# A change to a kernel

A Trainium2 kernel in raw Bass. Each change is traced through the code before it is run; then its result is given, and at the end why.

## The inputs

From the reference program:

~~~python
kernel_name = 'mk_sandwich_d1_jaxref_r4_2db92d'
_drawn_inputs = setup_inputs
def setup_inputs(seed: int=0):
    np.random.seed(seed)
    _w = jnp.asarray
    def _L0_attn_setup():
        import jax, jax.numpy as jnp
        import numpy as np
        DIM = 256
        EPS = 1e-05
        def _layernorm(x, w, b):
            mu = jnp.mean(x, axis=-1, keepdims=True)
            var = jnp.mean(jnp.square(x - mu), axis=-1, keepdims=True)
            return (x - mu) * jax.lax.rsqrt(var + EPS) * w + b
        key = jax.random.key(seed)
        ks = jax.random.split(key, 7)
        C = DIM
        x = jax.random.normal(ks[0], (4, 1024, C), dtype=jnp.float32)
        norm_w = jnp.ones((C,), dtype=jnp.float32)
        norm_b = jnp.zeros((C,), dtype=jnp.float32)
        s = 1.0 / np.sqrt(C)
        qkv_w = jax.random.uniform(ks[1], (3 * C, C), dtype=jnp.float32, minval=-s, maxval=s)
        qkv_b = jax.random.uniform(ks[2], (3 * C,), dtype=jnp.float32, minval=-s, maxval=s)
        proj_w = jax.random.uniform(ks[3], (C, C), dtype=jnp.float32, minval=-s, maxval=s)
        proj_b = jax.random.uniform(ks[4], (C,), dtype=jnp.float32, minval=-s, maxval=s)
        return {'x': x, 'norm_w': norm_w, 'norm_b': norm_b, 'qkv_w': qkv_w, 'qkv_b': qkv_b, 'proj_w': proj_w, 'proj_b': proj_b}
    _L0_attn_in = _L0_attn_setup()
    def _L0_ffn_setup():
        import jax, jax.numpy as jnp
        import numpy as np
        B, M, D = (4, 512, 256)
        N, P = (64, 32)
        key = jax.random.key(seed)
        k1, k2, k3, k4 = jax.random.split(key, 4)
        x = jax.random.normal(k1, (B, M, D), dtype=jnp.float32)
        phi = jax.random.normal(k2, (D, N, P), dtype=jnp.float32) * (1.0 / np.sqrt(D))
        W = jax.random.normal(k3, (N, D, D), dtype=jnp.float32) * (1.0 / np.sqrt(D))
        b = jax.random.normal(k4, (N, D), dtype=jnp.float32) * 0.01
        return {'x': x, 'phi': phi, 'W': W, 'b': b}
    _L0_ffn_in = _L0_ffn_setup()
    _d = {'L0_attn_x': _L0_attn_in['x'], 'L0_attn_norm_w': _L0_attn_in['norm_w'], 'L0_attn_norm_b': _L0_attn_in['norm_b'], 'L0_attn_qkv_w': _L0_attn_in['qkv_w'], 'L0_attn_qkv_b': _L0_attn_in['qkv_b'], 'L0_attn_proj_w': _L0_attn_in['proj_w'], 'L0_attn_proj_b': _L0_attn_in['proj_b'], 'L0_ffn_phi': _L0_ffn_in['phi'], 'L0_ffn_W': _L0_ffn_in['W'], 'L0_ffn_b': _L0_ffn_in['b']}
    _x0 = _d['L0_attn_x']
    _d['L0_attn_x'] = jax.random.normal(jax.random.fold_in(jax.random.key(seed), 1), (2, 2048, 256), dtype=_x0.dtype)
    del _x0
    return _d
def setup_inputs(seed=0):
    import zlib
    import numpy as np
    out = dict(_drawn_inputs(seed))
    spreads = {'L0_attn_norm_w': (1.0, 0.2), 'L0_attn_norm_b': (0.0, 0.1)}
    factors = {'L0_attn_proj_b': 8.0, 'L0_ffn_b': 8.0}
    for name, (base, spread) in spreads.items():
        noise = np.random.default_rng([zlib.crc32(name.encode()), seed]).standard_normal(out[name].shape)
        drawn = base * np.exp(spread * noise) if base else spread * noise
        out[name] = jnp.asarray(drawn.astype(out[name].dtype))
    for name, factor in factors.items():
        out[name] = (out[name] * factor).astype(out[name].dtype)
    return out
~~~

## The kernel

This version passes the check below. Parts that the changes do not touch are left out, as marked.

~~~python
import math
from contextlib import ExitStack
import concourse.bass as bass
from concourse import mybir
F32 = mybir.dt.float32
F16 = mybir.dt.float16
I32 = mybir.dt.int32
ALU = mybir.AluOpType
ACT = mybir.ActivationFunctionType
AX_X = mybir.AxisListType.X
AX_XY = mybir.AxisListType.XY
P = 128
EPS = 1e-5
X_SCALE = 2.0 ** 10
S_SCALE = 2.0 ** 12
# ... lines 16 to 21 stand in the diff
    def take(self, words, dtype=F32, rows=P):
        assert self.at + words <= self.words, (self.at, words, self.words)
        view = self.tensor[0:rows, self.at:self.at + words]
        self.at += words
        return view if dtype == F32 else view.bitcast(dtype)
PASSED = []
def wait_apart(eng, sem, value):
    eng.wait_ge(sem, value)
    eng.sem_inc(PASSED[0], 1)
class Count:
    def __init__(self, eng, sem):
        self.eng, self.sem, self.base, self.n = eng, sem, 0, 0
    def add(self, ins):
        ins.then_inc(self.sem, 1)
        self.n += 1
        return ins
    def wait(self):
        self.eng.wait_ge(self.sem, self.base + self.n)
    def wait_apart(self):
        wait_apart(self.eng, self.sem, self.base + self.n)
    def enter(self, i, per):
        self.outer = (self.base, self.n, per)
        self.base, self.n = self.base + self.n + i * per, 0
    def leave(self, turns):
# ... lines 46 to 48 left out
def build(nc, x, norm_w, norm_b, qkv_w, qkv_b, proj_wT, proj_b, phi, ffn_w, ffn_bT, out):
    B, T, C = x.shape
    N, D, _ = ffn_w.shape
    NP = phi.shape[1] * phi.shape[2]
    Q = phi.shape[2]
    NJ = T // P
    K = C // P
# ... lines 56 to 59 left out
    EP = P // Q
# ... lines 61 to 68 left out
    b_dram = nc.dram_tensor("expert_bias", [N, Q, D], F32, kind="Internal").ap()
    b_v = b_dram.rearrange("(t n) q e -> t (n q) e", n=EP)
    d_dram = nc.dram_tensor("logit_difference", [NJ, P, GJ, NP // EP], F32, kind="Internal").ap()
    with ExitStack() as ctx:
        def sb(name, shape, dt=F32):
            return ctx.enter_context(nc.sbuf_tensor(name, shape, dt))
        def sem(name):
            return ctx.enter_context(nc.semaphore(name))
# ... lines 77 to 80 left out
        ones16 = sb("ones16", [P, Q], F16)
# ... lines 82 to 90 left out
        A_sb = r_3[:, 0:1024].rearrange("p (b k c) -> p b k c", b=B, k=K)
        xbuf = r_3[:, 1024:2048].rearrange("p (i c) -> p i c", i=4)
        Wx = r_3[:, :].rearrange("p (n k e) -> p n k e", n=EP, k=K)
        ident = r_4[:, 0:P]
        bT = r_4[:, P:2 * P].rearrange("p (k n) -> p k n", k=K)
        byx = r_4[:, :].rearrange("p (w c) -> p w c", w=2)
        xx16 = xx[:, :, :, :].bitcast(F16)
        xxT = xx16.rearrange("p w j (h k t) -> p w j h k t", h=2, k=K)
        x3n = r_xn[:, 0:B * NJ * C].bitcast(F16).rearrange("p (b j h c) -> p b j h c", b=B, j=NJ, h=2)
        xy = r_y[:, :].rearrange("p (b j c) -> p b j c", b=B, j=NJ)
        yf = r_y[:, :].rearrange("p (b t c) -> p b t c", b=B, t=NT)
        yl0 = r_y[:, :].bitcast(F16).rearrange("p (b t h c) -> p b t h c", b=B, t=NT, h=2)[:, :, :, 0, :]
        yh0 = r_1[:, 4096:6160].bitcast(F16).rearrange("p (b t c) -> p b t c", b=B, t=NT // 2)
        yhl1 = r_xn[:, 4096:8208].bitcast(F16).rearrange("p (b t c) -> p b t c", b=B, t=NT // 2)
        def yh(b, t):
            return yh0[:, b, t, 0:C + 1] if t < NT // 2 else yhl1[:, b, t - NT // 2, 0:C + 1]
        def yl(b, t):
            return yl0[:, b, t] if t < NT // 2 else yhl1[:, b, t - NT // 2, YC:YC + C]
        a = Arena(r_xn, B * NJ * C + 16)
        w_raw = a.take(KS * C).rearrange("p (s c) -> p s c", s=KS)
        w_aug = a.take(KS * C).rearrange("p (s c) -> p s c", s=KS)
        wbc = a.take(C)
        bbc = a.take(C)
        a.at = NJ * C
        wpT = a.take(K * C).rearrange("p (k c) -> p k c", k=K)
        G = a.take(K * C).rearrange("p (k c) -> p k c", k=K)
# ... lines 117 to 125 stand in the diff
        a = Arena(r_2, 6656)
        Wt = a.take(4096).rearrange("p (w n k e) -> p w n k e", w=2, n=EP, k=K)
        xd = a.take(GJ * C).rearrange("p (j c) -> p j c", j=GJ)
        a = Arena(r_1, 6144)
        tF = a.take(1024).rearrange("p (w n) -> p w n", w=2)
        thl = a.take(1024, F16).rearrange("p (w h n) -> p w h n", w=2, h=2)
        dS = a.take(1024).rearrange("p (w n) -> p w n", w=2)
        yabs = a.take(1024).rearrange("p (w n) -> p w n", w=2)
        xsum = r_3[:, 1024:2048].rearrange("p (b m) -> p b m", b=B)
        a = Arena(r_2, 6656)
        a.take(4096)
        slT = a.take(2048).rearrange("p (k n b q) -> p k n b q", k=K, n=TB * EP, b=B)
        by = a.take(512).rearrange("p (w c) -> p w c", w=2)
        b_rows = by[0:N, 0]
        a = Arena(r_1, 6144)
        E1 = a.take(2048)
        ET1 = a.take(2048)
        E0 = r_xn[:, 0:2048]
        eT1 = r_xn[:, 2048:4096].bitcast(F16).rearrange("p (h t m) -> p h t m", h=2, t=NT)
        xdw = xx[:, 1].rearrange("p j c -> p (j c)")
        dB = xdw[:, 0:2048]
        ET0 = xdw[:, 2048:4096]
        Wz = xdw[:, 2048:4096].rearrange("p (n k e) -> p n k e", n=EP, k=K)
# ... lines 149 to 160 left out
        wm, pbm = sm.take(K), sm.take(2)
# ... lines 162 to 181 left out
        m1 = sm.take(8).rearrange("p (w g) -> p w g", w=2)
        ebias = sm.take(8).rearrange("p (w g) -> p w g", w=2)
        topT, top4 = sm.take(32), sm.take(EP + 1)
        mvC = sm.take(4).rearrange("p (w s) -> p w s", w=2)
        tl = sm.take(16).rearrange("p (w s) -> p w s", w=2)
        te = sm.take(6).rearrange("p (w s) -> p w s", w=2)
        ident16 = mvx.rearrange("p b j s -> p (b j s)").bitcast(F16)
        phw = phs[:, :, :, :].rearrange("p h k (q n m) -> p h k q n m", q=EP, n=NB)
        psL = ctx.enter_context(nc.psum_tensor("psL", [P, 2048], F32))
        psM = ctx.enter_context(nc.psum_tensor("psM", [P, 2048], F32))
        bk = [psM[:, i * 512:(i + 1) * 512] for i in range(4)]
        par_loaded, rows_loaded = sem("par_loaded"), sem("rows_loaded")
        x_loaded = [sem(f"x_loaded{g}") for g in range(XG + 1)]
        phi_loaded = sem("phi_loaded")
        W_loaded = [sem(f"W_loaded{i}") for i in range(2)]
        pool_const = sem("pool_const")
        PASSED[:] = [sem("passed")]
        dve_own, pool_own = sem("dve_own"), sem("pool_own")
        wprime_ready = sem("wprime_ready")
        wprod_done, wprod_evac = sem("wprod_done"), sem("wprod_evac")
        stats_x, n1_ready, r0_ready = sem("stats_x"), sem("n1_ready"), sem("r0_ready")
        ones_ready, xh_ready, xh_used = sem("ones_ready"), sem("xh_ready"), sem("xh_used")
        xT_evac = sem("xT_evac")
# ... lines 205 to 211 stand in the diff
        ry_ready, mv2_ready, r3_ready = sem("ry_ready"), sem("mv2_ready"), sem("r3_ready")
        x3_ready, x3h_ready, x3l_ready = sem("x3_ready"), sem("x3h_ready"), sem("x3l_ready")
        xd_ready, xdh_ready, xdl_ready = sem("xd_ready"), sem("xdh_ready"), sem("xdl_ready")
        xd_turned, ident16_ready, x1_turned, x1_copied = (
            sem("xd_turned"), sem("ident16_ready"), sem("x1_turned"), sem("x1_copied"))
        xs_done, xs_copied, xhalf_done, xhalf_ready = (
            sem("xs_done"), sem("xs_copied"), sem("xhalf_done"), sem("xhalf_ready"))
        d_done, t_ready, d_copied, s_split, slots_used = (
            sem("d_done"), sem("t_ready"), sem("d_copied"), sem("s_split"), sem("slots_used"))
        d_stored = [sem(f"d_stored{i}") for i in range(2)]
        slots_evac, slots_evac_act = sem("slots_evac"), sem("slots_evac_act")
        yp_done, y_out, ymx_ready = sem("yp_done"), sem("y_out"), sem("ymx_ready")
        brow_done, brow_ready, b_stored = sem("brow_done"), sem("brow_ready"), sem("b_stored")
        b_loaded = [sem(f"b_loaded{i}") for i in range(2)]
        W2_loaded, W3_loaded, b23_loaded = sem("W2_loaded"), sem("W3_loaded"), sem("b23_loaded")
        ysum_ready, scale_ready, all_scales = sem("ysum_ready"), sem("scale_ready"), sem("all_scales")
        rstd_ready = sem("rstd_ready")
        phi_max, phi_row, phi_top, phi_spread, phi_scale = (
            sem("phi_max"), sem("phi_row"), sem("phi_top"), sem("phi_spread"), sem("phi_scale"))
        yh_ready, yl_ready = sem("yh_ready"), sem("yl_ready")
        fold_const, zcol_ready = sem("fold_const"), sem("zcol_ready")
        usum_ready = sem("usum_ready")
        el1_pool, yl_pool, stats_read = sem("el1_pool"), sem("yl_pool"), sem("stats_read")
# ... lines 235 to 259 left out
        def logits_at(j):
            return psM if isinstance(j, int) and j == 0 else psL
        psL_ = [psL[:, i * 512:(i + 1) * 512] for i in range(4)]
# ... lines 263 to 273 left out
        def _(sp):
# ... lines 275 to 289 left out
            def store_d(nb, j):
                sp.wait_ge(d_copied, nb * NJ + (j + 3))
                for g in range(GJ):
                    sp.dma_start(d_dram[j, :, g, bass.ds(nb * P, P)].rearrange("(q r) m -> r q m", q=EP),
                                 dS[g * Q:(g + 1) * Q, j % 2, :].rearrange("r (q m) -> r q m", q=EP)).then_inc(d_stored[j % 2], 16)
# ... lines 295 to 340 left out
                wait_apart(sp, m0_masked, j)
                load_x1(j)
                load_d(j)
            sp.wait_ge(x1_copied, NJ // 2)
            load_x1(2)
            sp.wait_ge(m0_masked, 2)
            load_d(2)
            store(1, 0, 1)
            with sp.Fori(3, NJ) as j:
                loads(j)
                store(0, j - 3, 2 * j - 4)
                store(1, j - 2, 2 * j - 3)
            store(0, NJ - 3, 2 * NJ - 4)
            store(1, NJ - 2, 2 * NJ - 3)
            store(0, NJ - 2, 2 * NJ - 2)
            for b in (1, 0):
                sp.wait_ge(last_ready, 2 - b)
                sp.dma_start(out_v[:, b, NJ - 1, :], last_fo[:, 1 - b, :]).then_inc(out_stored[1 - b], 16)
            for i in range(2):
                sp.wait_ge(out_stored[i], 16 * (NJ + 1))
        @block.gpsimd
        def _(pool):
            own = Count(pool, pool_own)
            pool.sem_inc(fin_ready, 2)
# ... lines 365 to 378 stand in the diff
                own.wait()
                for q in range(EP):
                    own.add(nc.gpsimd.affine_select(out=w_fold[:, :].rearrange("p (q r) -> p q r", q=EP),
                                                    in_=w_fold[:, :].rearrange("p (q r) -> p q r", q=EP),
                                                    compare_op=ALU.not_equal, fill=1.0, base=-Q * q,
                                                    pattern=[[0, EP], [-1, Q]], channel_multiplier=1))
                    own.wait()
                    own.add(nc.gpsimd.memset(fmask[q * Q:(q + 1) * Q, q, :], 1.0))
                    own.wait()
                pool.sem_inc(fold_const, 1)
            def rsqrt(o, v):
                n = v.shape[1]
                return nc.gpsimd.tensor_tensor(o, v, epst[:, 0:1].broadcast_to([P, n]), ALU.pow)
            def x_terms(g):
                b, j, n = X_GROUPS[g]
                tn = slice(j, j + n)
                e2, nm = ve[:, g % 2 * 8:g % 2 * 8 + n], ve[:, g % 2 * 8 + GJ:g % 2 * 8 + GJ + n]
                pool.wait_ge(stats_x, g + 1)
                if g >= 2:
                    pool.wait_ge(n1_ready, g - 1)
                own.add(nc.gpsimd.tensor_scalar(e2, mvx[:, b, tn, 1], 1.0 + EPS, EPS * EPS, ALU.mult, ALU.add))
                own.wait()
                own.add(rsqrt(r1[:, b, tn], e2))
                own.add(nc.gpsimd.tensor_scalar(nm, mvx[:, b, tn, 0], -1.0, 0.0, ALU.mult, ALU.add))
                own.wait()
                nc.gpsimd.tensor_tensor(n1[:, b, tn], nm, r1[:, b, tn], ALU.mult).then_inc(n1_ready, 1)
            def residual_terms(b):
# ... lines 406 to 410 left out
                own.wait()
                own.add(rsqrt(r0[:, b], e1))
                own.wait()
# ... lines 414 to 419 left out
            nc.gpsimd.tensor_scalar(ident16, ident, 1.0, 0.0, ALU.mult, ALU.add).then_inc(ident16_ready, 1)
            fold_weights()
            def y_terms(b, p):
# ... lines 423 to 429 left out
                own.wait()
                rsqrt(ry[:, b, t2], e).then_inc(ry_ready, 1)
            def x3_terms(b, p):
# ... lines 433 to 441 left out
                own.wait()
                own.add(rsqrt(r3[:, b, t2], e))
                own.wait()
                nc.gpsimd.tensor_tensor(n3[:, b, t2], nm, r3[:, b, t2], ALU.mult).then_inc(r3_ready, 1)
            def x3_lo(b, p):
                t2 = slice(2 * p, 2 * p + 2)
                pool.wait_ge(x3h_ready, X_AT[b, p] + 1)
                nc.gpsimd.tensor_tensor(x3n[:, b, t2, 1, :], xy[:, b, t2, :], x3n[:, b, t2, 0, :],
                                        ALU.subtract).then_inc(x3l_ready, 1)
# ... lines 451 to 463 left out
            def lo_second(j):
                pool.wait_ge(eh_ready[0], 2 * j + 2)
                nc.gpsimd.tensor_tensor(eT0[:, 1, 8:16, :].rearrange("p t m -> p (t m)"), ET0[:, 1024:2048],
                                        eT0[:, 0, 8:16, :].rearrange("p t m -> p (t m)"), ALU.subtract).then_inc(el_pool, 1)
# ... lines 468 to 471 left out
            def finish(b, j, seq, n):
# ... lines 473 to 476 left out
                own.wait()
                own.add(rsqrt(t[:, 5:6], t[:, 4:5]))
                own.wait()
                own.add(nc.gpsimd.tensor_tensor(t[:, 6:7], t[:, 5:6], t[:, 2:3], ALU.mult))
                own.wait()
# ... lines 482 to 484 left out
                own.wait()
# ... lines 486 to 489 left out
            def last_rsqrt(b):
# ... lines 491 to 494 left out
                own.wait()
                rsqrt(te[:, w, 2:3], te[:, w, 1:2]).then_inc(rstd_ready, 1)
            for h in range(2):
                pool.wait_ge(eh_ready[1], 1 + h)
                t8 = slice(8 * h, 8 * h + 8)
                nc.gpsimd.tensor_tensor(eT1[:, 1, t8, :].rearrange("p t m -> p (t m)"), ET1[:, 1024 * h:1024 * h + 1024],
                                        eT1[:, 0, t8, :].rearrange("p t m -> p (t m)"), ALU.subtract).then_inc(el1_pool, 1)
# ... lines 502 to 504 left out
            own.wait()
            for i in range(2):
                pool.wait_ge(yh_ready, 7 + i)
                if i:
                    pool.wait_ge(ys_ready, 1)
                nc.gpsimd.tensor_tensor(yhl1[:, 0, 4 * i:4 * i + 4, YC:YC + C], ys[:, i], yhl1[:, 0, 4 * i:4 * i + 4, 0:C],
                                        ALU.subtract).then_inc(yl_pool, 1)
            lo_second(0)
            mean(1, 0)
            lo_second(1)
            finish(1, 0, 0, 0)
            mean(0, 1)
            finish(0, 0, 1, 0)
            def comb_pool(j):
                mean(1, 2 * j)
                finish(1, j, 2 * j, j)
                mean(0, 2 * j + 1)
                lo_second(j + 1)
            with pool.Fori(1, NJ - 2) as j:
                own.enter(j - 1, 10)
                comb_pool(j)
                finish(0, j, 2 * j + 1, j)
                own.leave(NJ - 3)
            comb_pool(NJ - 2)
            last_rsqrt(1)
            finish(0, NJ - 2, 2 * NJ - 3, NJ - 2)
# ... lines 531 to 537 stand in the diff
            def copy(o, i, scale=1.0):
                return nc.scalar.activation(o, i, ACT.Copy, scale=scale)
            def bias_rows():
                act.wait_ge(brow_done, 1)
                copy(b_rows, bk[1][0:N, 0:C]).then_inc(brow_ready, 1)
                act.wait_ge(brow_ready, 1)
                act.dma_start(b_dram, b_rows.unsqueeze(1).broadcast_to([N, Q, C])).then_inc(b_stored, 16)
            def xhat(t):
                b, j = t // NJ, t % NJ
                act.wait_ge(n1_ready, GROUP_OF[b, j] + 1)
                if t >= 4:
                    act.wait_ge(xh_used, t - 3)
                nc.scalar.activation(xbuf[:, t % 4, 0:C - 1], xres[:, b, j, 0:C - 1], ACT.Identity,
                                     bias=n1[:, b, j:j + 1], scale=r1[:, b, j:j + 1]).then_inc(xh_ready, 1)
            def xT_copy(p):
                b, j = 2 * p // NJ, 2 * p % NJ
                act.wait_ge(xh_used, 2 * p + 2)
                copy(xx[:, 1 - b, j:j + 2], bk[2 + p % 2][:, :].rearrange("p (j c) -> p j c", j=2)).then_inc(xT_evac, 1)
            def weights_copy():
                act.wait_ge(wprod_done, 1)
                copy(G, bk[0][:, :].rearrange("p (k c) -> p k c", k=K)).then_inc(wprod_evac, 1)
                act.wait_ge(wprod_done, 2)
                copy(U, bk[1][:, :].rearrange("p (k c) -> p k c", k=K)).then_inc(wprod_evac, 1)
            def S_copy(b):
                act.wait_ge(xh_used, NJ * (b + 1))
                copy(S_sb[:, b, 1, P:], psL[:, (2 * b + 1) * 512:(2 * b + 1) * 512 + P]).then_inc(S_evac, 1)
                copy(S_sb[:, b, 0, :], psL[:, 2 * b * 512:2 * b * 512 + C]).then_inc(S_evac, 1)
            def T_copy(b):
                o = (2 * b + 1) * 512 + C
                act.wait_ge(T_done, b + 1)
                copy(S_sb[:, b, 1, 0:P], psL[:, o:o + P]).then_inc(T_evac, 1)
            def R_copy(b):
                act.wait_ge(R_done, b + 1)
                copy(R[:, b], psL[:, 2 * b * 512:(2 * b + 1) * 512].rearrange("p (k c) -> p k c", k=K)).then_inc(R_evac, 1)
            def A_copy(b):
                act.wait_ge(A_done, b + 1)
                copy(A_sb[:, b], psL[:, (2 * b + 1) * 512:(2 * b + 2) * 512].rearrange("p (k c) -> p k c", k=K),
                     scale=1.0 / math.sqrt(C)).then_inc(A_evac, 1)
# ... lines 576 to 682 left out
            def slots_out_act(i):
                act.wait_ge(slots_used, NB * NJ + 2)
                k, b = i // 2, i % 2
                nc.scalar.activation(slT[:, k, :, b, :], psL[:, i * 512:(i + 1) * 512].rearrange("p (n q) -> p n q", q=Q),
# ... lines 687 to 798 left out
        def _(dve):
# ... lines 800 to 808 left out
            V.memset(xbuf[:, :, C - 1:C], 1.0).then_inc(ones_ready, 1)
            def stats(g):
                b, j, n = X_GROUPS[g]
                dve.wait_ge(x_loaded[g], 16)
                if g >= 2:
                    dve.wait_ge(stats_x, g - 1)
                for i in range(n):
                    own.add(V.bn_stats(stat[:, g % 2, i, :], xres[:, b, j + i, :]))
                own.wait()
                for i in range(n):
                    ins = V.bn_aggr(mvx[:, b, j + i, :], stat[:, g % 2, i, :])
                ins.then_inc(stats_x, 1)
            def bias_columns():
                for s in range(KS):
                    own.add(V.tensor_tensor_reduce(junk[:, s, :], w_raw[:, s, :], bbc, 1.0, 0.0, ALU.mult, ALU.add,
                                                   bcol[:, s:s + 1]))
            def weight_scale():
                dve.wait_ge(par_loaded, 16 * N_PAR)
                own.add(V.tensor_tensor(w_aug, w_raw, wbc.unsqueeze(1).broadcast_to([P, KS, C]), ALU.mult))
            def centre_projection():
                own.add(V.tensor_reduce(wm, wpT, AX_X, ALU.add))
                own.wait()
                own.add(V.tensor_scalar(wm, wm, 1.0 / C, None, ALU.mult))
                own.wait()
# ... lines 833 to 843 stand in the diff
                                        w_aug[:, :, C - 1:C].broadcast_to([P, KS, C - 1]), ALU.subtract))
                own.wait()
                V.tensor_tensor(w_aug[:, :, C - 1], bcol, qbc, ALU.add).then_inc(wprime_ready, 1)
            stats(0)
            stats(1)
            stats(2)
            stats(3)
            stats(4)
            proj_bias()
            weight_scale()
            stats(5)
            bias_columns()
            primed_weights()
            centre_projection()
            stats(6)
            stats(7)
            stats(8)
            def pow2_scale(i, top, least, done):
                c = slice(i, i + 1)
                own.add(V.tensor_scalar(gm[:, c], top, least, None, ALU.max))
                own.wait()
                own.add(V.tensor_scalar(gm[:, c].bitcast(I32), gm[:, c].bitcast(I32), 0x7F800000, None, ALU.bitwise_and))
                own.wait()
                own.add(V.tensor_scalar(isg[:, c], gm[:, c], 2.0 ** -TOP_EXP, None, ALU.mult))
                own.wait()
                V.reciprocal(sg[:, c], isg[:, c]).then_inc(done, 1)
# ... lines 870 to 875 stand in the diff
            pow2_scale(0, bk[0][:, C:C + 1], 2.0 ** -100, phi_scale)
            dve.wait_ge(phi_scale, 1)
            own.add(V.tensor_scalar(kap[:, 0:1], isg[:, 0:1], 1.0 / X_SCALE, None, ALU.mult))
            own.add(V.tensor_scalar(kap[:, 1:2], isg[:, 0:1], -1.0 / X_SCALE, None, ALU.mult))
            own.add(V.tensor_scalar(khalf, isg[:, 0:1], 0.5 / X_SCALE, None, ALU.mult))
            def phi_quadrants(k):
                for q in range(EP):
                    yield phf[:, k].rearrange("p (t q c) -> p q t c", q=EP, c=Q)[:, q], slice(512 * q, 512 * q + 512)
            for k in range(K):
                for src, c in phi_quadrants(k):
                    own.add(V.tensor_scalar(phs[:, 0, k, c].rearrange("p (t c) -> p t c", c=Q), src, sg[:, 0:1], None, ALU.mult))
            own.wait()
            for k in range(K):
                for src, c in phi_quadrants(k):
                    ins = V.scalar_tensor_tensor(phs[:, 1, k, c].rearrange("p (t c) -> p t c", c=Q), src, sg[:, 0:1],
                                                 phs[:, 0, k, c].rearrange("p (t c) -> p t c", c=Q), ALU.mult, ALU.subtract)
            ins.then_inc(phi_split, 1)
            def add_x(b, p):
                i = Y_AT[b, p]
                bank = H_BANKS[i][:, :].rearrange("p (j c) -> p j c", j=2)
                if i == 0:
                    dve.wait_ge(r0_ready, 2)
                dve.wait_ge(y_done, i + 1)
                for t in range(2):
                    V.scalar_tensor_tensor(xy[:, b, 2 * p + t, :], xres[:, b, 2 * p + t, :], r0[:, b, 2 * p + t:2 * p + t + 1],
                                           bank[:, t], ALU.mult, ALU.add).then_inc(y_added, 1)
            def split(nb, j):
# ... lines 903 to 905 left out
                own.wait()
                V.scalar_tensor_tensor(thl[:, j % 2, 1], tF[:, j % 2], S_SCALE, thl[:, j % 2, 0],
                                       ALU.mult, ALU.subtract).then_inc(s_split, 1)
            def residual(b, p):
                dve.wait_ge(ry_ready, Y_AT[b, p] + 1)
                for t in (2 * p, 2 * p + 1):
                    own.add(V.scalar_tensor_tensor(xres[:, b, t, :], xy[:, b, t, :], ry[:, b, t:t + 1],
                                                   xres[:, b, t, :], ALU.mult, ALU.add))
            def stats_x2(b, p):
                i = X_AT[b, p]
                own.wait()
                if i >= 2:
                    dve.wait_ge(mv2_ready, i - 1)
                for t in range(2):
                    own.add(V.bn_stats(stat[:, i % 2, t, :], xres[:, b, 2 * p + t, :]))
                own.wait()
                for t in range(2):
                    ins = V.bn_aggr(mv2[:, b, 2 * p + t, :], stat[:, i % 2, t, :])
                ins.then_inc(mv2_ready, 1)
            def xd_diff(p):
                t2, o2 = slice(2 * p, 2 * p + 2), slice(2 * (p % 2), 2 * (p % 2) + 2)
                dve.wait_ge(x3_ready, max(X_AT[0, p], X_AT[1, p]) + 1)
                if p >= 2:
                    dve.wait_ge(xd_turned, p - 1)
                V.tensor_tensor(xd[:, o2], xy[:, 0, t2, :], xy[:, 1, t2, :], ALU.subtract).then_inc(xd_ready, 1)
            def xd_lo(p):
                dve.wait_ge(xdh_ready, p + 1)
                V.tensor_tensor(xxT[:, 1, 2 * p:2 * p + 2, 1].rearrange("p j k t -> p j (k t)"),
                                bk[3][:, :].rearrange("p (j c) -> p j c", j=2),
# ... lines 935 to 941 stand in the diff
            xd_lo(1); split(0, 1); stats_x2(0, 3); residual(1, 3); split(0, 2); xd_diff(2)
            stats_x2(1, 3); residual(0, 4); xd_lo(2); split(0, 3); residual(0, 5); xd_diff(3)
            split(0, 4); stats_x2(0, 4); residual(1, 4); xd_lo(3); split(0, 5); stats_x2(1, 4)
            add_x(0, 7); stats_x2(0, 5); split(0, 6); residual(1, 5); xd_diff(4); stats_x2(1, 5)
            add_x(1, 6); residual(0, 6); xd_lo(4); split(0, 7); residual(0, 7); xd_diff(5)
            stats_x2(0, 6); split(0, 8); residual(1, 6); xd_lo(5); stats_x2(1, 6); add_x(1, 7)
            split(0, 9); stats_x2(0, 7); xd_diff(6); split(0, 10); residual(1, 7); xd_lo(6)
            stats_x2(1, 7); split(0, 11); split(0, 12); xd_diff(7); split(0, 13); xd_lo(7)
            split(0, 14); split(0, 15)
            def block_dve(nb, last):
                for j in range(1, NJ):
                    split(nb, j)
                    if j % 4 == 2:
                        y_bias((nb - 1) * TB + j // 4, j // 4, bk[2 + j // 4 % 2], by[:, j // 4 % 2],
                               b_loaded[j // 4 % 2], (nb - 1) * (8 * TB) + (16 * (j // 8) + 16))
                    if last and j == 1:
                        top_of(0)
                    if last and j == 4:
                        top_scale(0, bk[3][:, 0:EP])
                    if last and j in (6, 8, 10, 12):
                        y_lo((j - 6) // 2)
                if not last:
                    split(nb + 1, 0)
                    slots_out(nb, range(2 * K))
            def top_of(g):
                dve.wait_ge(ysum_ready, 8 * g + 10)
                own.add(V.tensor_reduce(pm[:, 1 + g:2 + g], ymx[:, 8 * g:8 * g + 8], AX_X, ALU.max))
                own.wait()
                own.add(V.transpose(topT, pm[:, 1 + g:2 + g].broadcast_to([P, Q])))
                own.wait()
                own.add(V.tensor_reduce(top4[:, EP:EP + 1], topT, AX_X, ALU.max))
                own.wait()
                V.tensor_scalar(top4[:, 0:EP], fmask[:, :, 0], top4[:, EP:EP + 1], None, ALU.mult).then_inc(top_masked, 1)
            def top_scale(g, folded):
                dve.wait_ge(top_folded, 1 + g)
                own.add(V.tensor_reduce(top4[:, EP:EP + 1], folded, AX_X, ALU.max))
                own.wait()
                pow2_scale(1 + g, top4[:, EP:EP + 1], gm[:, 1:2] if g else 2.0 ** -100, scale_ready)
            def slots_out(nb, halves, first=False):
# ... lines 981 to 983 left out
                for i in halves:
                    k, b = i // 2, i % 2
                    V.tensor_scalar(slT[:, k, :, b, :],
                                    psL[:, i * 512:(i + 1) * 512].rearrange("p (n q) -> p n q", q=Q),
                                    (0.5 - b) / (X_SCALE * S_SCALE), xhalf[:, i:i + 1],
                                    ALU.mult, ALU.add).then_inc(slots_evac, 1)
            def y_bias(i, q, bank, rows, loaded, value):
                dve.wait_ge(yp_done, i + 1)
                wait_apart(dve, loaded, value)
                V.tensor_tensor(yf[:, :, bass.ds(i, 1), :].rearrange("p b t c -> p b (t c)"),
                                bank.rearrange("p (b c) -> p b c", b=B),
                                rows.unsqueeze(1).broadcast_to([P, B, C]), ALU.add).then_inc(y_out, 1)
# ... lines 996 to 1000 left out
            def y_lo(i):
# ... lines 1002 to 1004 left out
                if i < 4:
                    V.scalar_tensor_tensor(yl0[:, b, t4], yf[:, b, t4, :], sg[:, 1:2], yh0[:, b, t4, 0:C],
                                           ALU.mult, ALU.subtract).then_inc(yl_ready, 1)
                else:
                    u4 = slice(4 * h - 8, 4 * h - 4)
                    V.scalar_tensor_tensor(yhl1[:, b, u4, YC:YC + C], yf[:, b, t4, :], sg[:, 2:3], yhl1[:, b, u4, 0:C],
                                           ALU.mult, ALU.subtract).then_inc(yl_ready, 1)
# ... lines 1012 to 1018 left out
            def lo(b, j, half):
                dve.wait_ge(eh_ready[b], 2 * j + 1 + half)
                V.tensor_tensor(eT[b][:, 1, 8 * half:8 * half + 8, :].rearrange("p t m -> p (t m)"),
                                ET[b][:, 1024 * half:1024 * half + 1024],
                                eT[b][:, 0, 8 * half:8 * half + 8, :].rearrange("p t m -> p (t m)"),
                                ALU.subtract).then_inc(el_ready[b], 1)
            def turn(b, j, half):
                dve.wait_ge(E_ready[b], 4 * j + 2 * half + 2)
                g2 = slice(2 * half, 2 * half + 2)
                V.transpose(ET[b].rearrange("p (t g r) -> p g t r", g=GJ, r=Q)[:, g2],
                            E[b].rearrange("p (g t c) -> p g t c", g=GJ, c=Q)[:, g2]).then_inc(ET_ready[b], 1)
# ... lines 1030 to 1038 left out
            def l_max(j, g):
                dve.wait_ge(l_done, 4 * j + g + 1)
                own.add(V.tensor_reduce(lmax[:, 0, g:g + 1], logits_at(j)[:, 512 * g:512 * g + 512], AX_X, ALU.max))
# ... lines 1042 to 1044 left out
            def mask1():
                own.wait()
# ... lines 1047 to 1054 left out
            def exp_bias(w, j, bank, folded, done):
                dve.wait_ge(folded, j + 1)
                own.add(V.tensor_reduce(m1[:, w], bank.rearrange("p (q g) -> p g q", q=EP), AX_X, ALU.max))
                own.wait()
# ... lines 1059 to 1094 left out
            def all_scale():
                dve.wait_ge(scale_ready, 2)
                own.add(V.tensor_tensor(rho, isg[:, 1:2], sg[:, 2:3], ALU.mult))
                V.tensor_scalar(epsc, sg[:, 2:3], math.sqrt(EPS), 2.0 ** 37, ALU.mult, ALU.min).then_inc(all_scales, 1)
            def first_tail(b):
# ... lines 1100 to 1102 left out
                own.wait()
# ... lines 1104 to 1151 left out
            def last_out(b):
                w = 1 - b
                dve.wait_ge(rstd_ready, 1 + w)
                own.add(V.tensor_scalar(last_u[:, w, :], bk[3 - b][:, 0:C], mvC[:, w, 0:1], te[:, w, 2:3], ALU.subtract, ALU.mult))
                own.wait()
# ... lines 1157 to 1171 left out
        def _(pe):
            mm = nc.tensor.matmul
            pe.sem_inc(slots_used, 2)
            pe.wait_ge(pool_const, 1)
            def bias_rows():
                pe.wait_ge(rows_loaded, 32)
                for k in range(K):
                    ins = mm(bk[1][0:N, k * P:(k + 1) * P], bT[:, k, :], ident[:, :], start=True, stop=True)
                ins.then_inc(brow_done, 1)
            def weight_products():
                pe.wait_ge(wprime_ready, 1)
                wq, wk, wv = w_aug[:, 0:K], w_aug[:, K:2 * K], w_aug[:, 2 * K:3 * K]
                for i in range(K):
                    for k in range(K):
                        ins = mm(bk[0][:, i * C:(i + 1) * C], wk[:, k, i * P:(i + 1) * P], wq[:, k, :], start=(k == 0), stop=(k == K - 1))
                ins.then_inc(wprod_done, 1)
                for i in range(K):
                    for k in range(K):
# ... lines 1190 to 1192 left out
                        ins = mm(bk[1][:, i * C:(i + 1) * C], wv[:, k, i * P:(i + 1) * P], wpT[:, k, :], start=(k == 0), stop=(k == K - 1))
                ins.then_inc(wprod_done, 1)
            def s_tile(t):
                b, j = t // NJ, t % NJ
                pe.wait_ge(xh_ready, t + 1)
                for k in range(K):
                    o = (b * K + k) * 512
                    mm(psL[:, o:o + C - k * P], xbuf[:, t % 4, k * P:(k + 1) * P], xbuf[:, t % 4, k * P:],
# ... lines 1201 to 1204 left out
                for k in range(K):
                    o = t % 2 * C + k * P
                    ins = nc.tensor.transpose(bk[2 + p % 2][:, o:o + P], xbuf[:, t % 4, k * P:(k + 1) * P], ident[:, :])
                ins.then_inc(xh_used, 1)
            def phi_turn():
                pe.wait_ge(phi_max, 1)
                pe.wait_ge(wprod_evac, 1)
                nc.tensor.transpose(bk[0][0:1, 0:P], pm[:, 0:1], ident[:, :]).then_inc(phi_row, 1)
            def phi_broadcast():
                pe.wait_ge(phi_top, 1)
                mm(bk[0][:, C:C + 1], one_row, gm[0:1, 0:1], start=True, stop=True).then_inc(phi_spread, 1)
            def T_step(b):
                pe.wait_ge(S_evac, K * (b + 1))
                o = (2 * b + 1) * 512 + C
                nc.tensor.transpose(psL[:, o:o + P], S_sb[:, b, 0, P:], ident[:, :]).then_inc(T_done, 1)
            def R_step(b):
                pe.wait_ge(wprod_evac, 2)
                o = 2 * b * 512
                for i in (1, 0):
                    if i == 0:
                        pe.wait_ge(T_evac, b + 1)
                    for k in range(K):
                        ins = mm(psL[:, o + i * C:o + (i + 1) * C], S_sb[:, b, k, i * P:(i + 1) * P], U[:, k, :],
                                 start=(k == 0), stop=(k == K - 1))
                ins.then_inc(R_done, 1)
            def A_step(b):
                pe.wait_ge(R_evac, b + 1)
                o = (2 * b + 1) * 512
# ... lines 1233 to 1244 stand in the diff
                for t in range(2):
                    for k in range(K):
# ... lines 1247 to 1252 stand in the diff
                    bias_rows()
                if t == NJ + 1:
                    weight_products()
                    T_step(0)
                if t == NJ + 3:
                    R_step(0)
                if t == NJ + 5:
                    A_step(0)
                if t == NJ + 6:
                    phi_turn()
                if t == NJ + 8:
                    phi_broadcast()
            pe.wait_ge(phi_scale, 1)
            def turn_xd(p):
                pe.wait_ge(xd_ready, p + 1)
                if p == 0:
                    pe.wait_ge(y_added, 16)
                else:
                    pe.wait_ge(xdl_ready, p)
                for t in range(2):
                    for k in range(K):
                        o = t * C + k * P
                        ins = nc.tensor.transpose(bk[3][:, o:o + P], xd[:, 2 * (p % 2) + t, k * P:(k + 1) * P], ident[:, :])
# ... lines 1276 to 1279 left out
            def d_tile(nb, j):
                pe.wait_ge(d_copied, nb * NJ + (j + 1))
                for k in range(K):
                    for hx, hp in ((0, 0), (0, 1), (1, 0)):
                        ins = mm(bk[j % 2][:, :].rearrange("p (q m) -> p q m", q=EP), xxT[:, 1, j, hx, k, :],
# ... lines 1285 to 1287 left out
            def slots(nb, j):
                pe.wait_ge(s_split, nb * NJ + (j + 3))
                for k in range(K):
                    for b in range(B):
# ... lines 1292 to 1294 left out
                        for hx, hs in ((0, 0), (0, 1), (1, 0)):
                            ins = mm(psL[:, i * 512:(i + 1) * 512], x3n[:, b, j, hx, k * P:(k + 1) * P],
                                     thl[:, j % 2, hs, :], start=(j == 0 and hx + hs == 0), stop=(j == NJ - 1 and hx == 1))
                ins.then_inc(slots_used, 1)
            def y_product(yb_, q, last):
# ... lines 1300 to 1307 left out
                for b in range(B):
                    for k in range(K):
                        for n in range(EP):
                            ins = mm(bk[2 + q % 2][n * Q:(n + 1) * Q, b * C:(b + 1) * C], slT[:, k, n * TB + q, b, :],
# ... lines 1312 to 1325 left out
            def token_sums():
# ... lines 1327 to 1329 left out
                for b in range(B):
                    for r in range(NJ // GJ):
                        for g in range(GJ):
                            ins = mm(bk[2 + b][g * Q:(g + 1) * Q, :], ones16[:, :],
                                     x3n[:, b, r * GJ + g].rearrange("p h c -> p (h c)"), start=(r == 0), stop=(r == NJ // GJ - 1))
                ins.then_inc(xs_done, 1)
            def half_sums():
                pe.wait_ge(xs_copied, B)
                for k in range(K):
                    for b in range(B):
                        for h in range(2):
                            ins = mm(bk[2][:, k * B + b:k * B + b + 1], xsum[:, b, h * C + k * P:h * C + (k + 1) * P], half_mean,
# ... lines 1342 to 1363 left out
            def top_fold(g, dst):
                pe.wait_ge(fold_const, 1)
                pe.wait_ge(top_masked, g + 1)
                mm(dst, w_fold[:, :], top4[:, 0:EP], start=True, stop=True).then_inc(top_folded, 1)
            def fold(w, j, dst, masked, folded):
                pe.wait_ge(masked, j + 1)
                mm(dst, w_fold[:, :], fmax[:, w].rearrange("p q g -> p (q g)"), start=True, stop=True).then_inc(folded, 1)
# ... lines 1371 to 1391 left out
            def logits(j, g, xj):
                for k in range(K):
                    for hx, hp in ((0, 0), (0, 1), (1, 0)):
                        for q in range(EP):
                            ins = mm(logits_at(j)[q * Q:(q + 1) * Q, g * 512:(g + 1) * 512], xj[:, hx, k, g * Q:(g + 1) * Q],
# ... lines 1397 to 1409 left out
            def high(b, t, acc, first):
                mm(acc, eT[b][:, 0, t, :], yh(b, t), start=first, stop=False)
                mm(acc[:, 0:C], eT[b][:, 0, t, :], yl(b, t), start=False, stop=False)
            def low(b, t, acc, last):
                return mm(acc, eT[b][:, 1, t, :], yh(b, t), start=False, stop=last)
# ... lines 1415 to 1480 left out
            def y_product3(q):
# ... lines 1482 to 1492 left out
                for b in range(B):
                    for k in range(K):
                        for n in range(EP):
                            ins = mm(psL_[q][n * Q:(n + 1) * Q, b * C:(b + 1) * C], slT[:, k, n * TB + q, b, :],
# ... lines 1497 to 1525 left out
def kernel(**inputs):
# ... lines 1527 to 1530 left out
    laid = {
# ... lines 1532 to 1537 left out
        "proj_b": inputs["L0_attn_proj_b"],
# ... lines 1539 to 1551 left out
~~~

## The check

Each version is built for the chip and then run in the instruction-level simulator with its race detector on. The run must end, and the outputs must be finite and agree with the reference within bounds. A version can fail by a data race, a semaphore race, a deadlock, NaN or inf, wrong values, a read of memory that it has not written, or a refusal by the build. The simulator fills memory that was never written with NaN and refuses most reads of bytes that still belong to an earlier tile.

## Change 1, to the kernel above

~~~diff
--- before.py
+++ after.py
@@ -16,6 +16,7 @@
 E_LOG = 14 * math.log(2.0)
 YC = 256 + 2
 TOP_EXP = 13
+WARM = 20
 class Arena:
     def __init__(self, tensor, words):
         self.tensor, self.words, self.at = tensor, words, 0
@@ -117,9 +118,8 @@
         U = a.take(K * C).rearrange("p (k c) -> p k c", k=K)
         S_sb = a.take(B * K * C).rearrange("p (b k c) -> p b k c", b=B, k=K)
         R = a.take(B * K * C).rearrange("p (b k c) -> p b k c", b=B, k=K)
-        pb_row = a.take(C, rows=1)
+        pb_rows = a.take(C)[P - Q:P]
         one_row = a.take(P, rows=1)
-        pb_sel = a.take(P, rows=1)
         a = Arena(r_1, 6144)
         phf = a.take(K * NP).rearrange("p (k n) -> p k n", k=K)
         junk = a.take(KS * C).rearrange("p (s c) -> p s c", s=KS)
@@ -205,7 +205,7 @@
         S_evac = sem("S_evac")
         T_done, T_evac = sem("T_done"), sem("T_evac")
         R_done, R_evac = sem("R_done"), sem("R_evac")
-        A_done, A_evac = sem("A_done"), sem("A_evac")
+        A_done, A_evac, A_biased = sem("A_done"), sem("A_evac"), sem("A_biased")
         top_masked, top_folded = sem("top_masked"), sem("top_folded")
         phi_split = sem("phi_split")
         y_done, y_added, ssq_ready = sem("y_done"), sem("y_added"), sem("ssq_ready")
@@ -365,14 +365,15 @@
             own.add(nc.gpsimd.memset(ident[:, :], 0.0))
             own.add(nc.gpsimd.memset(epst[:, 0:2], -0.5))
             own.add(nc.gpsimd.memset(epst[:, 2:3], -1.0))
-            own.add(nc.gpsimd.memset(pb_sel[:, 0:P - 1], 0.0))
-            own.add(nc.gpsimd.memset(pb_sel[:, P - 1:P], math.sqrt(C)))
             own.add(nc.gpsimd.memset(ones16[:, :], 1.0))
             own.add(nc.gpsimd.memset(one_row, 1.0))
             own.add(nc.gpsimd.memset(half_mean, 0.5 / (Q * X_SCALE)))
             own.wait()
             nc.gpsimd.affine_select(out=ident[:, :], in_=ident[:, :], compare_op=ALU.not_equal, fill=1.0,
                                     base=0, pattern=[[-1, P]], channel_multiplier=1).then_inc(pool_const, 1)
+            pool.wait_ge(pool_const, 1)
+            nc.gpsimd.memset(pb_rows[0:Q - 1], 0.0).then_inc(pool_const, 1)
+            pool.wait_ge(pool_const, 2)
             def fold_weights():
                 own.add(nc.gpsimd.memset(w_fold[:, :], 0.0))
                 own.add(nc.gpsimd.memset(fmask, 0.0))
@@ -531,7 +532,7 @@
             last_rsqrt(0)
         @block.scalar
         def _(act):
-            act.dma_start(pb_row, proj_b.rearrange("(o c) -> o c", o=1)).then_inc(rows_loaded, 16)
+            act.dma_start(pb_rows[Q - 1:Q], proj_b.rearrange("(o c) -> o c", o=1)).then_inc(rows_loaded, 16)
             act.dma_start(bT[:, :, :], ffn_bT.rearrange("(k p) n -> p k n", p=P)).then_inc(rows_loaded, 16)
             act.sem_inc(d_copied, 2)
             act.sem_inc(ysum_ready, 2)
@@ -833,11 +834,15 @@
                 V.tensor_tensor(wpT, wpT, wm.unsqueeze(2).broadcast_to([P, K, C]), ALU.subtract).then_inc(wprime_ready, 1)
             def proj_bias():
                 dve.wait_ge(rows_loaded, 32)
-                own.add(V.tensor_reduce(pbm[0:1, 0:1], pb_row, AX_X, ALU.add))
-                own.wait()
-                own.add(V.tensor_scalar(pbm[0:1, 1:2], pbm[0:1, 0:1], 1.0 / C, None, ALU.mult))
-                own.wait()
-                own.add(V.tensor_scalar(pb_row, pb_row, pbm[0:1, 1:2], None, ALU.subtract))
+                dve.wait_ge(pool_const, 2)
+                own.add(V.tensor_reduce(pbm[P - Q:P, 0:1], pb_rows, AX_X, ALU.add))
+                own.wait()
+                own.add(V.tensor_scalar(pbm[P - Q:P, 1:2], pbm[P - Q:P, 0:1], 1.0 / C, None, ALU.mult))
+                own.wait()
+                own.add(V.tensor_scalar(pb_rows, pb_rows, pbm[P - Q:P, 1:2], None, ALU.subtract))
+            def bias_row(b):
+                dve.wait_ge(A_evac, b + 1)
+                V.tensor_tensor(A_sb[P - Q:P, b, 1, :], A_sb[P - Q:P, b, 1, :], pb_rows, ALU.add).then_inc(A_biased, 1)
             def primed_weights():
                 own.wait()
                 own.add(V.tensor_tensor(w_aug[:, :, 0:C - 1], w_aug[:, :, 0:C - 1],
@@ -870,6 +875,7 @@
             dve.wait_ge(phi_loaded, 16)
             V.tensor_reduce(pm[:, 0:1], phf.rearrange("p k n -> p (k n)"), AX_X, ALU.max,
                             apply_absolute_value=True).then_inc(phi_max, 1)
+            bias_row(0)
             dve.wait_ge(phi_row, 1)
             V.tensor_reduce(gm[0:1, 0:1], bk[0][0:1, 0:P], AX_X, ALU.max).then_inc(phi_top, 1)
             dve.wait_ge(phi_spread, 1)
@@ -935,7 +941,7 @@
                                 xxT[:, 1, 2 * p:2 * p + 2, 0].rearrange("p j k t -> p j (k t)"),
                                 ALU.subtract).then_inc(xdl_ready, 1)
             add_x(0, 0); add_x(0, 1); residual(0, 0); stats_x2(0, 0); add_x(0, 2); residual(0, 1)
-            add_x(0, 3); residual(0, 2); add_x(1, 0); add_x(1, 1); residual(0, 3); add_x(1, 2)
+            bias_row(1); add_x(0, 3); residual(0, 2); add_x(1, 0); add_x(1, 1); residual(0, 3); add_x(1, 2)
             residual(1, 0); add_x(1, 3); stats_x2(1, 0); add_x(0, 4); stats_x2(0, 1); residual(1, 1)
             add_x(0, 5); xd_diff(0); stats_x2(1, 1); add_x(1, 4); stats_x2(0, 2); xd_lo(0)
             add_x(1, 5); residual(1, 2); add_x(0, 6); xd_diff(1); split(0, 0); stats_x2(1, 2)
@@ -1233,12 +1239,11 @@
                 for i in range(K):
                     for k in range(K):
                         ins = mm(psL[:, o + i * C:o + (i + 1) * C], G[:, k, i * P:(i + 1) * P], R[:, b, k, :],
-                                 start=(k == 0), stop=(k == K - 1 and i == 0))
-                ins = mm(psL[:, o + C:o + 2 * C], pb_sel[:, :], pb_row, start=False, stop=True)
+                                 start=(k == 0), stop=(k == K - 1))
                 ins.then_inc(A_done, 1)
             def h_pair(b, p):
                 i = Y_AT[b, p]
-                pe.wait_ge(A_evac, b + 1)
+                pe.wait_ge(A_biased, b + 1)
                 pe.wait_ge(xT_evac, NJ if b else NJ // 2)
                 if H_AFTER[i]:
                     pe.wait_ge(y_added, H_AFTER[i])
@@ -1247,6 +1252,8 @@
                         ins = mm(H_BANKS[i][:, t * C:(t + 1) * C], xx[:, 1 - b, 2 * p + t, k * P:(k + 1) * P], A_sb[:, b, k, :],
                                  start=(k == 0), stop=(k == K - 1))
                 ins.then_inc(y_done, 1)
+            for i in range(WARM):
+                mm(bk[0][:, 0:P], ident[:, :], ident[:, :], start=True, stop=True)
             for t in range(B * NJ):
                 s_tile(t)
                 if t == 7:
~~~

### Trace

1. Hunks in order.
   - `WARM = 20` is new.
   - In the `r_xn` arena, `pb_row` (1 row) and `pb_sel` go. `pb_rows` comes: 256 words, partitions 96..127.
   - Semaphore `A_biased` is new.
   - Pool loses two `pb_sel` memsets. It gains waits on `pool_const` and a memset of `pb_rows[0:Q - 1]`.
   - The ACT queue's DMA of `proj_b` now lands in `pb_rows[Q - 1:Q]`.
   - DVE `proj_bias` works on 32 partitions and `bias_row(b)` is new. `bias_row(0)` follows `phi_max` and `bias_row(1)` precedes `add_x(0, 3)`.
   - PE drops the `pb_sel` matmul. `h_pair` waits on `A_biased`, and 20 matmuls go into `bk[0][:, 0:P]`.

2. Arena. B=2, NJ=16, C=256, K=2, Q=32. From `a.at = 4096`: `wpT` ends at 4608, `G` 5120, `U` 5632, `S_sb` 6656, `R` 7680, `pb_rows` 7936, `one_row` 8064. The arena holds 8208, and the old end was 8192. It has shrunk.

3. Who writes `pb_rows` before DVE reads it? Partition 127 is written by the DMA, counted in `rows_loaded`, and DVE waits for 32, the full count of two DMAs. Partitions 96..126 are written by the Pool memset, the increment that takes `pool_const` to 2, and DVE executes `dve.wait_ge(pool_const, 2)`. The two writes share no partition. Every byte is written and ordered.

4. Could `pool_const` be met by the wrong increment? `affine_select` increments to 1, Pool waits for 1, and only then issues the memset. PE's wait at 1 is thus met only by the identity, and DVE's wait at 2 by both. Pool waits here on nothing from DVE. The removed `own.add` calls precede the same `own.wait()`, whose value is computed from `n`, so the Pool counts stay consistent.

5. Operands. `pb_rows`, `pbm[P - Q:P, ...]` and `A_sb[P - Q:P, b, 1, :]` all start at partition 96. The Trainium skill's VectorE page warns of two SBUF inputs starting in different quadrants; here both inputs of the `tensor_tensor` start in quadrant 3. `pbm` is `sm.take(2)`; the small arena's line is left out, but `take` defaults to `rows=P`. `pbm` columns 0 and 1 are written for all 32 rows before they are read, with `own.wait()` between.

6. Arithmetic. Before, column 127 of `pb_sel` held sqrt(256)=16, so row 127 of block i=1 received 16·pb, and `A_copy` scaled by 1/16. The net was pb on A row 255. Now `bias_row` runs after `A_copy` and adds pb without scale to `A_sb[127, b, 1, :]`, which is the same row. Partitions 96..126: sum 0, mean 0, 0-0=0, added 0. The row's own mean is subtracted per partition, as before. The values agree.

7. PSUM group in `A_step`. For i=0 the group is k=0 start, k=1 stop; i=1 is the same in the other 256 columns. The second start clears bits of the bank, but the i=0 group is already complete and its data stays. `ins` is now the last k=1, i=1 matmul, so `A_done` follows all matmuls in PE order. This closes.

8. Is the last write to `pb_rows` ordered before `bias_row` reads it on DVE? `proj_bias` ends in `own.add(...)` without a wait. `primed_weights` opens with `own.wait()`, which covers that count, and it comes long before `bias_row(0)`. `bias_row` itself waits for `A_evac` b+1, so ACT's write to `A_sb` is complete. Its output is signalled by `A_biased`, and `h_pair` waits for b+1. DVE is the only printed incrementer: 1 after b=0, 2 after b=1.

9. Did the removed `A_evac` wait on PE protect a bank? PE now waits `A_biased >= b + 1`, which fires only after DVE saw `A_evac >= b + 1`. The old order is implied.

10. Who overwrites `pb_rows` later? `x3n` with b=1, j=14 covers words 7680..7935. Its source is `xy(1, 14)`, from `h_pair(1, 7)`, which waits for `A_biased` 2 and hence for the DVE read of `bias_row(1)`. `Wx` over `A_sb` in `r_3` should need finished `h_pair` reads; the last of those come after both biases. Closed as far as printed.

11. Warm matmuls. `ident` is ready at `pool_const` 1, which PE awaits first. They write `bk[0]` columns 0..127; the first printed real use is `weight_products`, on the same engine with start. Readers of `bk[0]` wait for `wprod_done`, which comes later. PE writes land in issue order by the Trainium skill's PSUM page. All operands are fp32 and 128 columns stay within the bank.

12. Can `bias_row(0)` deadlock? DVE has already issued all stats and `phi_max`. PE reaches `A_step(0)` at t=21, `phi_turn` at t=22 and `phi_broadcast` at t=24. Only the last needs `phi_top`, which now needs `A_evac` 1. At t=24 `s_tile(24)` has already taken `xh_used` to 25. ACT must therefore issue `A_copy(0)` before any wait for `xh_used` 26, such as `xT_copy(12)` or `xhat(29)`. ACT's order is left out. A copy following the step at t=21 would normally satisfy this, and `R_copy(0)` has to come even earlier for PE to pass t=21.

13. Can `bias_row(1)` deadlock? It sits after `add_x(0, 2)` and `residual(0, 1)`, so `y_added` is 6. `A_step(1)` must precede `h_pair(1, 0)`. By the DVE order, the pairs before that are (0,0) to (0,3). The fourth pair can reuse only a bank of the first three, all added by then, so `H_AFTER` for it should be at most 6. PE need not wait for a later addition. `residual(0, 1)` needs `ry_ready`, as before. ACT's place for `A_copy(1)` is not printed; it would hang if, for instance, a wait for `y_added` above 6 stood before it.

14. Weighing. Initialisation, quadrants, scale and reuse all close. What remains is a possible cycle through ACT's unprinted order at the two `A_evac` waits. The riskiest new access is DVE's in-place add on `A_sb`, closed by `dve.wait_ge(A_evac, b + 1)` before it and `pe.wait_ge(A_biased, b + 1)` after it. The forecast is a pass, with deadlock as the main alternative.

Verdict before the run: it passes the check (chance of passing: 84 in 100).

### Result

The version passed the check. It also gave the right result on a Trainium2 chip.

## Why change 1 passed

A near version failed with a data race:

~~~text
RaceCondition: Serialization hazard (Pool instruction with Q7 core 0 writing SBUF partitions 96-111 then Pool instruction with Q7 core 6 writing SBUF partitions 96-111): the earlier instruction is Pool instruction #13 and engine Pool is only synchronized with Pool instructions through #12 when the current instruction issues; two Q7 cores both reading, or both writing, the same 16 SBUF partitions at the same time can corrupt data and hang the Pool engine (seen on trn2 hardware). Make the Pool engine wait for the earlier instruction's completion before it issues the current one.
Earlier instruction:
[cut]
~~~

From that version to this one:

~~~diff
--- before.py
+++ after.py
@@ -374,4 +374,5 @@
             pool.wait_ge(pool_const, 1)
             nc.gpsimd.memset(pb_rows[0:Q - 1], 0.0).then_inc(pool_const, 1)
+            pool.wait_ge(pool_const, 2)
             def fold_weights():
                 own.add(nc.gpsimd.memset(w_fold[:, :], 0.0))
~~~

The easiest place to break was Pool's new memset. `pb_rows` starts at partition 96, so in `memset(pb_rows[0:Q - 1], 0.0)` Q7 core 0 serves partitions 96-111. An instruction whose operand starts at partition 0, such as `affine_select` on `ident` before it, or the `e2` operation in `x_terms` and `memset(w_fold[:, :], 0.0)` after it, serves the same partitions with core 6.

The message states the rule: two Q7 cores both reading or both writing the same 16 partitions at once can corrupt data and hang Pool, as seen on trn2. The Trainium skill's GPSIMD page adds that a core starts its next instruction without waiting for the others.

`pool.wait_ge(pool_const, 1)` separates `affine_select` from the memset. `pool.wait_ge(pool_const, 2)` separates the memset from later Pool work. The near version lacks only this second wait, and its message reports core 0 writing 96-111, then core 6 writing 96-111. The cut message names neither operand, but the earlier instruction is this memset: the added wait, the only line that differs, waits for its completion. DVE's own wait at 2 orders DVE, not Pool's next instruction.

The value path also holds: `bias_row` adds the centred bias after `A_copy` has applied its scale, between `A_evac` and `A_biased`. The version passed the check and gave the right result on the chip.

The trace in hindsight. The pass was foreseen for sound reasons on values and cross-engine order, with steps 6 and 8 deciding those. The closest risk, though, was never tested: step 4 follows `pool_const` through Pool's wait at 1 and the waits of PE and DVE, and no step asks which Q7 cores serve partitions 96-111 or what Pool's wait at 2 protects. Step 14 names DVE's add on `A_sb` as riskiest; the near run failed on Pool instead.

The arena sums, 8064 against 8192, and the `xh_used` values 25 and 26 recount correctly.

Steps 12 and 13 rested on left-out ACT order and bank tables, and step 11 on an unprinted dtype. The pass settles the deadlock doubt for the run made.

To carry over. When a Pool instruction is added whose operand starts at a partition other than 0, work out which Q7 core serves each 16 partitions there and in the Pool instructions on both sides, and look for a Pool wait on completion wherever the cores differ.
